# A change to a kernel

A Trainium2 kernel in raw Bass. Each change is traced through the code before it is run; then its result is given, and at the end why.

## The inputs

From the reference program:

~~~python
kernel_name = 'mk_vit_tower_d2_tok_img768_r4_24424e'
~~~

The reference program's inputs, by name, type and shape:

~~~text
x: float32 [64, 3, 64, 64]
L0_tok_ln_gamma: float32 [3840]
L0_tok_ln_beta: float32 [3840]
L0_tok_w: float32 [3840, 192]
L0_tok_b: float32 [192]
L0_attn_w_qkv: float32 [192, 576]
L0_attn_b_qkv: float32 [576]
L0_attn_scale: float32 [12]
L0_attn_w_proj: float32 [192, 192]
L0_attn_b_proj: float32 [192]
L0_ffn_gumbel_weights: float32 [3]
L0_ffn_n1l_g: float32 [192]
L0_ffn_n1l_b: float32 [192]
L0_ffn_n1s_g: float32 [192]
L0_ffn_n1s_b: float32 [192]
L0_ffn_w_qkv: float32 [192, 576]
L0_ffn_w_proj: float32 [192, 192]
L0_ffn_b_proj: float32 [192]
L0_ffn_n2l_g: float32 [192]
L0_ffn_n2l_b: float32 [192]
L0_ffn_n2s_g: float32 [192]
L0_ffn_n2s_b: float32 [192]
L0_ffn_w_fc1: float32 [192, 768]
L0_ffn_b_fc1: float32 [768]
L0_ffn_w_fc2: float32 [768, 192]
L0_ffn_b_fc2: float32 [192]
L1_attn_W_attn: float32 [576, 192]
L1_attn_W_out: float32 [192, 192]
L1_attn_lambda_q1: float32 [8]
L1_attn_lambda_k1: float32 [8]
L1_attn_lambda_q2: float32 [8]
L1_attn_lambda_k2: float32 [8]
L1_ffn_Wg: float32 [192, 4]
L1_ffn_bg: float32 [4]
L1_ffn_We: float32 [4, 192, 8]
L1_ffn_be: float32 [4, 8]
L1_ffn_W1: float32 [4, 8, 192, 768]
L1_ffn_b1: float32 [4, 8, 768]
L1_ffn_W2: float32 [4, 8, 768, 192]
L1_ffn_b2: float32 [4, 8, 192]
~~~

## The kernel

This version passes the check below. Parts that the changes do not touch are left out, as marked.

~~~python
from contextlib import ExitStack
import numpy as np
import concourse.bass as bass
from concourse import mybir
# ... lines 5 to 10 stand in the diff
SIDE = IMG // PATCH
NTOK = SIDE * SIDE
TOK = B * NTOK
T = TOK // P
TB = P // NTOK
D = 192
HC = D // 2
H, HH, HD = 12, 6, 16
HALF = TOK // 2
IB = B // 2
HID = 768
MC = HID // P
# ... lines 23 to 26 left out
KEEP = (D, D // 2, D // 3)
G, E, KG, KE = 4, 8, 2, 4
# ... lines 29 to 34 stand in the diff
             if not (i in (-1, PATCH) and j in (-1, PATCH))]
    moves = [(0, 0), (0, -1), (0, 1), (-1, 0), (1, 0)]
# ... lines 37 to 43 left out
def repeat(ap, axis, n):
    ap = ap.unsqueeze(axis)
    shape = list(ap.shape)
    shape[axis] = n
    return ap.broadcast_to(shape)
# ... lines 49 to 56 stand in the diff
                sems[name] = ctx.enter_context(nc.semaphore(name))
            return sems[name]
        ident = sb("ident", [P, P])
        ones = sb("ones", [P, P])
# ... lines 61 to 63 left out
        tri = sb("tri", [P, E * E])
# ... lines 65 to 67 left out
        minus_half = sb("minus_half", [P, T])
        rows_sb = sb("rows_sb", [1, 2048])
        cols_sb = sb("cols_sb", [HC, 24])
        b1_sb = sb("b1_sb", [P, MC])
        gum = sb("gum", [P, 5])
# ... lines 73 to 83 stand in the diff
        z = sb("z", [P, T, D])
        xn = sb("xn", [P, T, D])
        V = sb("V", [P, T, D])
        xT = sb("xT", [HC, 2, TOK])
        osb = sb("osb", [P, 2, D])
        oT = sb("oT", [HC, 2, 2, P])
# ... lines 90 to 95 stand in the diff
        cbias = sb("cbias", [P, D])
        smx = sb("smx", [HC, 2, IB])
        ssum = sb("ssum", [HC, 2, IB])
        srec = sb("srec", [HC, 2, IB])
        arena = sb("arena", [P, 24320])
        at = [0]
        def view(parts, n):
            v = arena[0:parts, at[0]:at[0] + n]
            at[0] += n
            return v
# ... lines 106 to 109 left out
        at[0] = 0
# ... lines 111 to 114 left out
        at[0] = 0
# ... lines 116 to 120 left out
        peff = [view(P, H * H) for _ in range(2)]
        oD = [view(P, D) for _ in range(2)]
# ... lines 123 to 143 stand in the diff
                gat += size
        def gview(which, part):
            return gparts[which, part]
        bank = [ctx.enter_context(nc.psum_tensor(f"bank{i}", [P, 512], F32)) for i in range(8)]
        full = [sem(f"bank{i}_full") for i in range(8)]
        free = [sem(f"bank{i}_free") for i in range(8)]
        uses, used = {}, [0] * 8
        def use(b, *key):
            uses[key] = (b, used[b])
            used[b] += 1
        def claim(*key):
            b, k = uses[key]
            if k:
                nc.tensor.wait_ge(free[b], k)
            return bank[b]
        def filled(eng, *key):
            b, k = uses[key]
            eng.wait_ge(full[b], k + 1)
            return bank[b]
        def was_read(eng, *key):
            b, k = uses[key]
            eng.wait_ge(free[b], k + 1)
        def full_of(*key):
            return full[uses[key][0]]
        def free_of(*key):
            return free[uses[key][0]]
        def plan_transposes(L):
            for n in range(2):
                for k in range(2):
                    use(2 + k, L, "xT", n, k)
# ... lines 174 to 197 left out
        for L in "AB":
# ... lines 199 to 212 left out
        for t in range(T + 1):
            if t < T:
# ... lines 215 to 236 stand in the diff
            load(sp, "const", gamma5[:], a["gamma5"])
            for c in range(FC):
                sp.dma_start(w5[:, c], a["w5"][c]).then_inc(sem(f"in_pixels{c}"), 16)
                sp.dma_start(xf[:, c], a["xf"][c]).then_inc(sem(f"in_pixels{c}"), 16)
                if c == 0:
# ... lines 242 to 244 left out
                    load(sp, "const", blockmask[:], a["blockmask"])
# ... lines 246 to 251 stand in the diff
            load(sp, "A", wout["A"][:], a["woutA"].rearrange(halves, p=HC))
# ... lines 253 to 257 left out
            for L in "BD":
                load(sp, L, weights[L][:], a[f"wqkv{L}"].rearrange(halves, p=HC))
# ... lines 260 to 277 stand in the diff
        def row(name, n=D):
            return rows_sb[0:1, ROW[name]:ROW[name] + n]
        @block.gpsimd
        def _(pool):
            step = [0]
            def link(ins):
                step[0] += 1
                ins.then_inc(sem("pool_step"), 1)
                pool.wait_ge(sem("pool_step"), step[0])
            nc.gpsimd.memset(ones[:], 1.0).then_inc(sem("ones_set"), 1)
            nc.gpsimd.memset(minus_half[:], -0.5).then_inc(sem("ones_set"), 1)
            pool.wait_ge(sem("ones_set"), 2)
            for n in range(2):
                s = slice(4 * n, 4 * n + 4)
                pool.wait_ge(sem("tokvar"), n + 1)
                nc.gpsimd.tensor_tensor(out=tokst[:, s, 3:4].rearrange("p t o -> p (t o)"), in0=tokst[:, s, 2:3].rearrange("p t o -> p (t o)"), in1=minus_half[:, s],
                                        op=ALU.pow).then_inc(sem("tokrstd"), 1)
            if True:
# ... lines 296 to 306 left out
                for dst, src in (("boutS", "boutB"), ("b2S", "b2")):
                    for c0, c1, g in ((0, KEEP[2], 4), (KEEP[2], KEEP[1], 3), (KEEP[1], D, 0)):
                        times(rows_sb[0:1, ROW[dst] + c0:ROW[dst] + c1], rows_sb[0:1, ROW[src] + c0:ROW[src] + c1], g, 0, 1)
# ... lines 310 to 324 stand in the diff
                if t >= 2:
                    pool.wait_ge(sem("D_rows"), t - 1)
# ... lines 327 to 333 stand in the diff
                act.wait_ge(sem(f"in_pixels{c}"), 32)
                nc.scalar.activation(xsq[:, c], xf[:, c], ACT.Square).then_inc(sem("squares"), 1)
            def transposed(L, affine):
                for n in range(2):
                    for k in range(2):
                        ps = filled(act, L, "xT", n, k)
                        dst = xT[:, k, n * HALF:(n + 1) * HALF]
                        if affine:
                            c = affine[n] + k
                            ins = nc.scalar.activation(dst, ps[0:HC, :], ACT.Identity, scale=cols_sb[:, c:c + 1], bias=cols_sb[:, c + 2:c + 3])
# ... lines 344 to 349 stand in the diff
                        ps = filled(act, L, "qk", n, o)
# ... lines 351 to 354 left out
                        ins.then_inc(free_of(L, "qk", n, o), 1)
                for t in range(T):
                    ps = filled(act, L, "V", t)
                    nc.scalar.activation(V[:, t, :], ps[:, 0:D], ACT.Copy).then_inc(free_of(L, "V", t), 1)
# ... lines 359 to 367 left out
                        nc.scalar.activation(p, p, ACT.Exp, scale={"A": 1.0, "B": HD ** -0.5}[L]).then_inc(sem(f"{L}_exp"), 1)
# ... lines 369 to 385 left out
            for i in (3, 2, 1, 0):
                for m in range(MC):
                    ps = filled(act, "fc1", i, m)
                    nc.scalar.activation(hT[i][:, m, :], ps[:, :], ACT.Gelu, bias=b1_sb[:, m:m + 1]).then_inc(free_of("fc1", i, m), 1)
            act.wait_ge(sem("lam_sums"), 1)
            nc.scalar.activation(lam[:, 2:4], lam[:, 0:2], ACT.Exp).then_inc(sem("lam_exp"), 1)
            transposed("D", None)
            for t in range(T):
                ps = filled(act, "D", "qk", t)
                nc.scalar.activation(qkD[:, t, :], ps[:, 0:2 * D], ACT.Copy).then_inc(free_of("D", "qk", t), 1)
                ps = filled(act, "D", "V", t)
                nc.scalar.activation(V[:, t, :], ps[:, 0:D], ACT.Copy).then_inc(free_of("D", "V", t), 1)
            for t in range(T + 3):
                if t < T:
                    act.wait_ge(sem("D_shifted"), t + 1)
                    nc.scalar.activation(scD[t % 3], scD[t % 3], ACT.Exp, scale=(HD // 2) ** -0.5).then_inc(sem("D_exp"), 1)
                if t >= 3:
                    q = t - 3
                    ps = filled(act, "D", "oT", q)
# ... lines 405 to 425 stand in the diff
            def link(ins):
                step[0] += 1
                ins.then_inc(sem("dve_step"), 1)
                dve.wait_ge(sem("dve_step"), step[0])
            tt, ts, stt = nc.vector.tensor_tensor, nc.vector.tensor_scalar, nc.vector.scalar_tensor_tensor
# ... lines 431 to 460 left out
            ln = [0]
            def layernorm(src, dst, name, ready=None):
                for n in range(2):
                    for t in range(4 * n, 4 * n + 4):
                        if ready:
                            ready(t)
                        link(nc.vector.bn_stats(out=stats[:, t, :], in_=src[:, t, :]))
                    for t in range(4 * n, 4 * n + 4):
                        ins = nc.vector.bn_aggr(out=mv[:, t, :], in_=stats[:, t, :])
                        if t < 4 * n + 3:
                            link(ins)
                        else:
                            ins.then_inc(sem("ln_stats"), 1)
                for n in range(2):
                    ln[0] += 1
                    dve.wait_ge(sem("ln_rstd"), ln[0])
                    for t in range(4 * n, 4 * n + 4):
                        ts(out=dst[:, t, :], in0=src[:, t, :], scalar1=mv[:, t, 0:1], scalar2=rstd[:, t:t + 1],
                           op0=ALU.subtract, op1=ALU.mult).then_inc(sem(f"normed_{name}"), 1)
# ... lines 480 to 525 left out
            layernorm(z, xn, "B", lambda t: dve.wait_ge(sem("normed_z"), t + 1))
# ... lines 527 to 545 left out
            link(nc.vector.memset(headfac[:], 1.0))
# ... lines 547 to 552 stand in the diff
                    q = qkD[:, t, 0:D].rearrange("p (h x) -> p h x", h=H)
# ... lines 554 to 556 left out
                    sc, mx = scD[t % 3], mxD[t % 3]
# ... lines 558 to 560 left out
                    tt(out=sc3, in0=sc3, in1=repeat(mx, 2, H), op=ALU.subtract).then_inc(sem("D_shifted"), 1)
                if 0 <= t - 1 < T:
                    q = t - 1
                    sc, mx = scD[q % 3], mxD[q % 3]
# ... lines 565 to 572 left out
                    tt(out=peff[q % 2], in0=sc[:, 0:H * H], in1=sc[:, H * H:2 * H * H], op=ALU.add).then_inc(sem("D_probs"), 1)
                if 0 <= t - 3 < T:
                    q = t - 3
                    dve.wait_ge(sem("D_weighed"), q + 1)
                    if q >= 2:
                        dve.wait_ge(full_of("D", "oT", q - 2), uses["D", "oT", q - 2][1] + 1)
                    nc.vector.reduce_sum(oD[q % 2], prodV[q % 2].rearrange("p (y x) -> p y x", x=H), AX_X).then_inc(sem("D_rows"), 1)
                if t >= 5:
# ... lines 581 to 632 stand in the diff
            pe.wait_ge(sem("ones_set"), 2)
# ... lines 634 to 653 left out
            first = range(T // 2)
# ... lines 655 to 668 left out
            def transposes(L):
                for n in range(2):
                    for k in range(2):
                        ps = claim(L, "xT", n, k)
                        for j in range(4):
                            t = 4 * n + j
                            if k == 0:
                                pe.wait_ge(sem(f"normed_{L}"), t + 1)
                            ins = nc.tensor.transpose(ps[0:HC, j * P:(j + 1) * P], xn[:, t, k * HC:(k + 1) * HC], ident[:])
                        ins.then_inc(full_of(L, "xT", n, k), 1)
# ... lines 679 to 757 left out
            for i, p0, p1, k in ((2, 0, KEEP[2], 0), (1, KEEP[2], KEEP[1], 0), (0, 0, HC, 1)):
                for m in range(MC):
                    ps = claim("fc1", i, m)
                    mm(ps[:, :], w1[p0:p1, k, m * P:(m + 1) * P], xT[p0:p1, k, HALF:TOK], start=(i == 2), stop=True, skip_group_check=(i != 2)).then_inc(full_of("fc1", i, m), 1)
            for t in range(T):
                ps = claim("fc2", t)
                col = slice((t % 4) * P, (t % 4 + 1) * P)
                if t < T // 2:
# ... lines 766 to 768 left out
                    mm(ps[:, 0:D], ones[0:1, :], row("b2"), start=False, stop=True).then_inc(full_of("fc2", t), 1)
                else:
                    mm(ps[:, 0:D], ones[0:1, :], row("b2S"), start=True, stop=False)
                    for i in (2, 1, 0):
                        for m in range(MC):
# ... lines 774 to 779 stand in the diff
            for t in range(T):
                for k in range(2):
                    was_read(pe, "D", "xT", t // 4, k)
                for name, c0, c1 in (("qk", 0, 2 * D), ("V", 2 * D, 3 * D)):
# ... lines 784 to 786 left out
                    ins.then_inc(full_of("D", name, t), 1)
            for t in range(T + 1):
                if t < T:
# ... lines 790 to 793 left out
                    ins.then_inc(full_of("D", "oT", t), 1)
                if t >= 1:
                    was_read(pe, "D", "oT", t - 1)
                    ps = claim("D", "proj", t - 1)
# ... lines 798 to 837 stand in the diff
    import concourse.bacc as bacc
# ... lines 839 to 841 left out
    order, rows = pixel_layout()
    padded = np.pad(i["x"], ((0, 0), (0, 0), (1, 1), (1, 1)))
# ... lines 844 to 851 left out
    arr = {
# ... lines 853 to 868 left out
    c = np.arange(HC)
# ... lines 870 to 875 stand in the diff
              i["L1_ffn_bg"], i["L1_ffn_be"].reshape(NE)]
# ... lines 877 to 883 left out
    for at, name in ((4, "n1l"), (8, "n1s"), (12, "n2l"), (16, "n2s")):
# ... lines 885 to 895 left out
~~~

## The check

Each version is built for the chip and then run in the instruction-level simulator with its race detector on. The run must end, and the outputs must be finite and agree with the reference within bounds. A version can fail by a data race, a semaphore race, a deadlock, NaN or inf, wrong values, a read of memory that it has not written, or a refusal by the build. The simulator fills memory that was never written with NaN and refuses most reads of bytes that still belong to an earlier tile. The race detector takes semaphore waits and drains, with what follows from them, as order. Queue order serves between TensorE's matmuls and transposes, except in the row-tile case below; on another engine it does not order a compute instruction's write after an earlier compute instruction's read, whatever the distance. It also counts as data races, when nothing orders them, two engines on one PSUM bank and 32-partition quadrant, reads included; two matmuls from different row tiles of one tiling mode into one bank and quadrant; and two Pool instructions in which different Q7 cores both read or both write the same 16 partitions, the cores being counted from each operand's start partition. A wait on an engine's compute instruction covers its earlier compute instructions. Most reads of SBUF or PSUM bytes last written under another tensor's name are refused, padding included.

## Change 1, to the kernel above

~~~diff
--- before.py
+++ after.py
@@ -5,6 +5,8 @@
 from concourse.alu_op_type import AluOpType as ALU
 ACT = mybir.ActivationFunctionType
 F32 = mybir.dt.float32
+U32 = mybir.dt.uint32
+I32 = mybir.dt.int32
 AX_X = mybir.AxisListType.X
 P = 128
 B, NCH, IMG, PATCH = 64, 3, 64, 16
@@ -29,6 +31,11 @@
 NE = G * E
 EPS_LN, EPS_GATE = 1e-5, 1e-6
 LAMBDA_INIT = 0.8 - 0.6 * float(np.exp(-0.3 * 12))
+KSEL = KG * KE
+SLOTS = TOK + P
+META = 1 + NE
+ROWN = D + META
+GROUPS = ((0, 4), (4, 8))
 NEG = -1.0e30
 def pixel_layout():
     order = [(c, i, j) for c in range(NCH) for i in range(-1, PATCH + 1) for j in range(-1, PATCH + 1)
@@ -49,8 +56,10 @@
 def vit_tower(nc, a, out):
     ctx = ExitStack()
     with ctx:
-        def sb(name, shape):
-            return ctx.enter_context(nc.sbuf_tensor(name, shape, F32))
+        def sb(name, shape, dtype=F32):
+            return ctx.enter_context(nc.sbuf_tensor(name, shape, dtype))
+        dispatch = nc.dram_tensor("dispatch", (NE * SLOTS, ROWN), F32, kind="Internal").ap()
+        summed = nc.dram_tensor("summed", (TOK + P, D), F32, kind="Internal").ap()
         sems = {}
         def sem(name):
             if name not in sems:
@@ -73,11 +82,24 @@
         lamv = sb("lamv", [P, 4, 8])
         lam = sb("lam", [P, 8])
         headfac = sb("headfac", [P, 2, H])
-        weights = {L: sb(f"wqkv{L}", [HC, 2, 3 * D]) for L in "ABD"}
+        wab = sb("wab", [HC, 2 * 2 * 3 * D])
+        weights = {L: wab[:, n * 6 * D:(n + 1) * 6 * D].rearrange("p (k n) -> p k n", k=2) for n, L in enumerate("AB")}
+        weights["D"] = sb("wqkvD", [HC, 2, 3 * D])
         wout = {L: sb(f"wout{L}", [HC, 2, D]) for L in "ABDS"}
         w1 = sb("w1", [HC, 2, HID])
         w2 = sb("w2", [P, MC, D])
-        w2s = [sb(f"w2s{i}", [P, MC, KEEP[i]]) for i in range(3)]
+        w2small = sb("w2small", [P, MC * sum(KEEP)])
+        w2s = [w2small[:, MC * sum(KEEP[:i]):MC * sum(KEEP[:i + 1])].rearrange("p (m n) -> p m n", m=MC) for i in range(3)]
+        mo_w1 = [w1, wab[:, 0:2 * HID].rearrange("p (k m) -> p k m", k=2)]
+        mo_w2 = [w2, w2small[:, 0:MC * D].rearrange("p (m d) -> p m d", m=MC)]
+        mo_b1 = [sb(f"mo_b1{u}", [P, MC]) for u in range(2)]
+        slot1 = sb("slot1", [P, NE])
+        prefix = sb("prefix", [P, P])
+        steps = sb("steps", [P, T - 1])
+        slots_u = sb("slots_u", [P, T, KSEL], U32)
+        starts = sb("starts", [P, NE + 1], I32)
+        counts = sb("counts", [P, NE], I32)
+        number_u = sb("number_u", [P, 1], U32)
         wr = sb("wr", [HC, 2, G + NE])
         b2all = sb("b2all", [NE, D])
         h = sb("h", [P, T, D])
@@ -90,6 +112,7 @@
         stats = sb("stats", [P, T, 6])
         mv = sb("mv", [P, T, 2])
         rstd = sb("rstd", [P, T])
+        numbers = sb("numbers", [P, T + 1])
         tokst = sb("tokst", [P, T, 4])
         tmpt = sb("tmpt", [P, 2, D])
         colsum = sb("colsum", [P, D])
@@ -123,21 +146,32 @@
         at[0] = 0
         hT = [view(P, MC * HALF).rearrange("p (m t) -> p m t", m=MC) for _ in range(4)]
         at[0] = 0
-        mo_w1 = [view(HC, 2 * HID).rearrange("p (k m) -> p k m", k=2) for _ in range(2)]
-        mo_w2 = [view(P, MC * D).rearrange("p (m d) -> p m d", m=MC) for _ in range(2)]
-        mo_b1 = [view(P, MC) for _ in range(2)]
-        mo_hT = view(P, MC * HALF).rearrange("p (m t) -> p m t", m=MC)
-        lgG = view(P, T * G).rearrange("p (r e) -> p r e", e=G)
-        lgE = view(P, T * NE).rearrange("p (r e) -> p r e", e=E)
-        comb = view(P, T * NE).rearrange("p (t e) -> p t e", t=T)
-        cmpa = view(P, 4 * T * NE * 2)
-        cmpb = view(P, 4 * T * NE * 2)
-        gwork = view(P, 6 * T * NE)
+        at[0] = 3072 + 4 * 2304 + 3 * 288 + 3 * 24 + 2 * 144 + 2 * 192
+        cmpa = view(P, 4 * NE * E)
+        cmpb = view(P, 4 * NE * E)
+        gwork = view(P, 2 * 4 * (G + NE) + 4 * (1 + G))
+        lgG = view(P, 4 * G).rearrange("p (r e) -> p r e", e=G)
+        lgE = view(P, 4 * NE).rearrange("p (r e) -> p r e", e=E)
+        sel = view(P, T * NE).rearrange("p (t e) -> p t e", t=T)
+        earlier = view(P, (T + 1) * NE).rearrange("p (t e) -> p t e", t=T + 1)
+        key = view(P, 4 * NE).rearrange("p (t e) -> p t e", t=4)
+        top8 = view(P, T * KSEL).rearrange("p (t k) -> p t k", t=T)
+        tiles_f = view(P, 3 * NE).rearrange("p (a e) -> p a e", a=3)
+        tilecmp = view(P, NE * (T - 1)).rearrange("p (e k) -> p e k", e=NE)
         cT = view(NE, T * P).rearrange("p (t x) -> p t x", t=T)
         y = view(P, T * D).rearrange("p (t d) -> p t d", t=T)
+        xrow = view(P, T * ROWN).rearrange("p (t n) -> p t n", t=T)
+        padrow = view(P, ROWN)
+        assert at[0] <= 24320
+        at[0] = 0
+        mo_hT = view(P, MC * P).rearrange("p (m t) -> p m t", m=MC)
+        mo_x = view(P, ROWN)
+        mo_xT = view(HC, 2 * P).rearrange("p (k t) -> p k t", k=2)
+        mo_meta = view(P, 2 * META)
+        mo_res = view(P, D)
         gparts = {}
         gat = 0
-        for which, r_, n_ in (("G", T, G), ("E", T * G, E)):
+        for which, r_, n_ in (("G", 4, G), ("E", 4 * G, E)):
             for part, size in (("sel", r_ * n_), ("d", r_ * n_), ("mx", r_)):
                 v = gwork[:, gat:gat + size]
                 gparts[which, part] = v.rearrange("p (r e) -> p r e", e=n_) if part != "mx" else v
@@ -215,22 +249,35 @@
                 use(2 + t % 2, "D", "oT", t)
             if t >= 1:
                 use(6 + t % 2, "D", "proj", t - 1)
-        plan_transposes("R")
-        for t in range(T):
-            use(4 + t % 2, "logit", t)
-        for t in range(T):
-            use(6, "cT", t)
-            use(7, "y0", t)
+            for g, (t0, t1) in enumerate(GROUPS):
+                if t != t1:
+                    continue
+                for q in range(t0, t1):
+                    use(4 + q % 2, "R", "xT", q)
+                for q in range(t0, t1):
+                    use(q % 2, "logit", q)
+                use(4, "place", g)
+                for q in range(t0, t1):
+                    use(q % 2, "cT", q)
+                    use(5, "y0", q)
+        use(4, "counts")
         moe_base = list(used)
         lots = {}
         def load(eng, lot, dst, src):
             lots[lot] = lots.get(lot, 0) + 16
             eng.dma_start(dst, src).then_inc(sem(f"in_{lot}"), 16)
-        LOT = {"const": 16 * 8, "A": 16 * 2, "B": 16 * 2, "D": 16 * 2, "mlp": 16 * 2, "small": 16 * 7,
+        LOT = {"const": 16 * 12, "A": 16 * 2, "B": 16 * 2, "D": 16 * 2, "mlp": 16 * 2, "small": 16 * 7,
                "route": 16 * 2}
         def loaded(eng, lot):
             eng.wait_ge(sem(f"in_{lot}"), LOT[lot])
         halves = "(k p) n -> p k n"
+        MAXT = KSEL * T + NE
+        ACC0 = 16
+        def load_expert(eng, u, e):
+            one = bass.ds(e, 1)
+            eng.dma_start(mo_w1[u][:], a["moe_w1"][one].rearrange("o (k p) n -> p (o k) n", p=HC)).then_inc(sem(f"in_expert{u}"), 16)
+            eng.dma_start(mo_w2[u][:], a["moe_w2"][one].rearrange("o (m p) n -> p (o m) n", p=P)).then_inc(sem(f"in_expert{u}"), 16)
+            eng.dma_start(mo_b1[u][:], a["moe_b1"][one].rearrange("o p m -> p (o m)")).then_inc(sem(f"in_expert{u}"), 16)
         block = ctx.enter_context(nc.Block())
         @block.sync
         def _(sp):
@@ -246,6 +293,10 @@
                     load(sp, "const", headmask[:], a["headmask"])
                     load(sp, "const", selfmask[:], a["selfmask"])
                     load(sp, "const", tri[:], a["tri"])
+                    load(sp, "const", slot1[:], a["slot1"])
+                    load(sp, "const", prefix[:], a["prefix"])
+                    load(sp, "const", steps[:], a["steps"])
+                    load(sp, "const", numbers[:], a["numbers"])
                     load(sp, "small", rows_sb[:], a["rows"])
                     load(sp, "small", cols_sb[:], a["cols"])
             load(sp, "A", weights["A"][:], a["wqkvA"].rearrange(halves, p=HC))
@@ -260,18 +311,32 @@
                 load(sp, L, wout[L][:], a[f"wout{L}"].rearrange(halves, p=HC))
             load(sp, "mlp", w1[:], a["w1"].rearrange(halves, p=HC))
             load(sp, "mlp", w2[:], a["w2"].rearrange("(m p) n -> p m n", p=P))
-            was_read(sp, "D", "proj", T - 1)
-            with sp.Fori(0, NE // 2) as pair:
-                e = pair * 2
-                for u in range(2):
-                    sp.wait_ge(full[1], e * 4 + (moe_base[1] + 4 * (u - 1)))
-                    sp.dma_start(mo_w1[u], a["moe_w1"][bass.ds(e + u, 1)].rearrange("o (k p) n -> p (o k) n", p=HC)).then_inc(sem(f"in_expert{u}"), 16)
-                    sp.dma_start(mo_w2[u], a["moe_w2"][bass.ds(e + u, 1)].rearrange("o (m p) n -> p (o m) n", p=P)).then_inc(sem(f"in_expert{u}"), 16)
-                    sp.dma_start(mo_b1[u], a["moe_b1"][bass.ds(e + u, 1)].rearrange("o p m -> p (o m)")).then_inc(sem(f"in_expert{u}"), 16)
+            was_read(sp, "fc2", T - 1)
+            for u in range(2):
+                load_expert(sp, u, u)
             for t in range(T):
-                sp.wait_ge(free[t % 2], moe_base[t % 2] + 4 * (NE - 1) + t // 2 + 1)
-                sp.dma_start(out[t * P:(t + 1) * P, :], y[:, t, :]).then_inc(sem("out_stored"), 16)
-            sp.wait_ge(sem("out_stored"), 16 * T)
+                was_read(sp, "y0", t)
+                sp.dma_start(summed[t * P:(t + 1) * P, :], y[:, t, :]).then_inc(sem("sums_begun"), 16)
+            sp.wait_ge(sem("table_ready"), 1)
+            sp.dma_start(summed[TOK:TOK + P, :], padrow[:, 0:D]).then_inc(sem("sums_begun"), 16)
+            with sp.Fori(0, NE) as e:
+                n = sp.value_load(counts[0:1, bass.ds(e, 1)], min_val=0, max_val=TOK)
+                sp.dma_start(dispatch[bass.ds(e * SLOTS + n, P), :], padrow).then_inc(sem("padded"), 16)
+            sp.wait_ge(sem("padded"), 16 * NE)
+            sp.wait_ge(sem("dispatched"), 16 * KSEL * T)
+            with sp.Fori(0, NE) as e:
+                first = sp.value_load(starts[0:1, bass.ds(e, 1)], min_val=0, max_val=MAXT - 1)
+                end = sp.value_load(starts[0:1, bass.ds(e + 1, 1)], min_val=1, max_val=MAXT)
+                with sp.Fori(first, end) as i:
+                    at_row = sp.snap(nc.s_assert_within(e * SLOTS + (i - first) * P, 0, NE * SLOTS - P))
+                    sp.wait_ge(sem("rows_free"), i + 1)
+                    sp.dma_start(mo_x, dispatch[bass.ds(at_row, P), :]).then_inc(sem("rows_in"), 16)
+            total = sp.value_load(starts[0:1, NE:NE + 1], min_val=1, max_val=MAXT)
+            sp.wait_ge(sem("rows_free"), total + 1)
+            sp.dma_start(mo_x, dispatch[0:P, :]).then_inc(sem("rows_in"), 16)
+            sp.wait_ge(sem("accumulated"), total * 16 + ACC0)
+            sp.dma_start(out[:, :], summed[0:TOK, :]).then_inc(sem("out_stored"), 16)
+            sp.wait_ge(sem("out_stored"), 16)
         ROW = {"tokb": 0, "bqkvA": D, "boutA": 4 * D, "boutB": 5 * D, "b2": 6 * D, "route": 7 * D,
                "boutS": 7 * D + 64, "b2S": 8 * D + 64}
         COL = {"bqkA": 0, "n1l": 4, "n1s": 8, "n2l": 12, "n2s": 16, "scaleA": 20}
@@ -310,15 +375,18 @@
                 for i in range(3):
                     nc.gpsimd.tensor_scalar(out=w2s[i][:], in0=w2[:, :, 0:KEEP[i]], scalar1=gum[:, i:i + 1], scalar2=None, op0=ALU.mult).then_inc(sem("small_weights"), 1)
             ln = [0]
-            def ln_rstd(first=0):
-                for n in range(2):
-                    s = slice(4 * n, 4 * n + 4)
-                    ln[0] += 1
-                    pool.wait_ge(sem("ln_stats"), ln[0])
-                    link(nc.gpsimd.tensor_scalar(out=rstd[:, s], in0=mv[:, s, 1:2].rearrange("p t o -> p (t o)"), scalar1=EPS_LN, scalar2=None, op0=ALU.add))
-                    nc.gpsimd.tensor_tensor(out=rstd[:, s], in0=rstd[:, s], in1=minus_half[:, s], op=ALU.pow).then_inc(sem("ln_rstd"), 1)
+            def ln_rstd(t0, t1):
+                s = slice(t0, t1)
+                ln[0] += 1
+                pool.wait_ge(sem("ln_stats"), ln[0])
+                link(nc.gpsimd.tensor_scalar(out=rstd[:, s], in0=mv[:, s, 1:2].rearrange("p t o -> p (t o)"), scalar1=EPS_LN, scalar2=None, op0=ALU.add))
+                nc.gpsimd.tensor_tensor(out=rstd[:, s], in0=rstd[:, s], in1=minus_half[:, s], op=ALU.pow).then_inc(sem("ln_rstd"), 1)
             for _ in range(5):
-                ln_rstd()
+                ln_rstd(0, 4)
+                ln_rstd(4, 8)
+            link(nc.gpsimd.memset(padrow, 0.0))
+            nc.gpsimd.tensor_copy(padrow[:, D:D + 1], numbers[:, T:T + 1]).then_inc(sem("pad_ready"), 1)
+            nc.gpsimd.tensor_copy(xrow[:, :, D:D + 1], numbers[:, 0:T].unsqueeze(2)).then_inc(sem("pad_ready"), 1)
             for t in range(T):
                 pool.wait_ge(sem("D_probs"), t + 1)
                 was_read(pool, "D", "V", t)
@@ -327,7 +395,25 @@
                 p = peff[t % 2].rearrange("p (a b) -> p a b", a=H)
                 v = V[:, t, :].rearrange("p (b x) -> p x b", x=HD)
                 nc.gpsimd.tensor_tensor(out=prodV[t % 2].rearrange("p (a x b) -> p a x b", a=H, x=HD), in0=repeat(p, 2, HD), in1=repeat(v, 1, H), op=ALU.mult).then_inc(sem("D_weighed"), 1)
-            ln_rstd()
+            pool.wait_ge(sem("pad_ready"), 2)
+            for g, (t0, t1) in enumerate(GROUPS):
+                ln_rstd(t0, t1)
+                pool.wait_ge(sem("slots_ready"), g + 1)
+                for t in range(t0, t1):
+                    for k in range(KSEL):
+                        pool.indirect_dma_start(out=dispatch, out_offset=bass.IndirectOffsetOnAxis(ap=slots_u[:, t, k:k + 1], axis=0),
+                                                in_=xrow[:, t, :], in_offset=None).then_inc(sem("dispatched"), 16)
+            pool.wait_ge(sem("table_ready"), 1)
+            total = pool.value_load(starts[0:1, NE:NE + 1], min_val=1, max_val=MAXT)
+            link(nc.gpsimd.tensor_copy(number_u[:], numbers[:, T:T + 1]))
+            pool.wait_ge(sem("sums_begun"), 16 * (T + 1))
+            pool.indirect_dma_start(out=summed, out_offset=bass.IndirectOffsetOnAxis(ap=number_u[:, 0:1], axis=0),
+                                    in_=padrow[:, 0:D], in_offset=None, compute_op=ALU.add).then_inc(sem("accumulated"), 16)
+            with pool.Fori(0, total) as i:
+                pool.wait_ge(free[0], i + (moe_base[0] + 1))
+                pool.sem_inc(sem("adding"), 1)
+                pool.indirect_dma_start(out=summed, out_offset=bass.IndirectOffsetOnAxis(ap=number_u[:, 0:1], axis=0),
+                                        in_=mo_res, in_offset=None, compute_op=ALU.add).then_inc(sem("accumulated"), 16)
         @block.scalar
         def _(act):
             for c in range(FC):
@@ -344,6 +430,14 @@
                         else:
                             ins = nc.scalar.activation(dst, ps[0:HC, :], ACT.Copy)
                         ins.then_inc(free_of(L, "xT", n, k), 1)
+            def route(g, t0, t1):
+                for t in range(t0, t1):
+                    ps = filled(act, "R", "xT", t)
+                    nc.scalar.activation(xT[:, :, t * P:(t + 1) * P], ps[0:HC, 0:2 * P].rearrange("p (k x) -> p k x", k=2), ACT.Copy).then_inc(free_of("R", "xT", t), 1)
+                act.wait_ge(sem("gate_shifted"), 2 * g + 1)
+                nc.scalar.activation(gview("G", "d"), gview("G", "d"), ACT.Exp).then_inc(sem("gate_exp"), 1)
+                act.wait_ge(sem("gate_shifted"), 2 * g + 2)
+                nc.scalar.activation(gview("E", "d"), gview("E", "d"), ACT.Exp).then_inc(sem("gate_exp"), 1)
             def attention(L):
                 for n in range(2):
                     for o in range(4):
@@ -405,21 +499,29 @@
                     if q >= 2:
                         act.wait_ge(full_of("D", "proj", q - 2), uses["D", "proj", q - 2][1] + 1)
                     nc.scalar.activation(oT[:, q % 2, :, :].rearrange("p k x -> p (k x)"), ps[0:HC, 0:2 * P], ACT.Copy).then_inc(free_of("D", "oT", q), 1)
-            transposed("R", None)
-            act.wait_ge(sem("gate_shifted"), 1)
-            nc.scalar.activation(gview("G", "d"), gview("G", "d"), ACT.Exp).then_inc(sem("gate_exp"), 1)
-            act.wait_ge(sem("gate_shifted"), 2)
-            nc.scalar.activation(gview("E", "d"), gview("E", "d"), ACT.Exp).then_inc(sem("gate_exp"), 1)
-            with act.Fori(0, NE // 2) as pair:
-                e = pair * 2
+                for g, (t0, t1) in enumerate(GROUPS):
+                    if t == min(t1 + 3, T + 2):
+                        route(g, t0, t1)
+            act.wait_ge(sem("table_ready"), 1)
+            def expert(u, e, reload):
+                loads = act.snap((e - u) * 24 + 48)
+                act.wait_ge(sem("table_ready"), 1)
+                act.wait_ge(sem(f"in_expert{u}"), loads)
+                first = act.value_load(starts[0:1, bass.ds(e, 1)], min_val=0, max_val=MAXT - 1)
+                end = act.value_load(starts[0:1, bass.ds(e + 1, 1)], min_val=1, max_val=MAXT)
+                with act.Fori(first, end) as i:
+                    act.wait_ge(full[0], i + moe_base[0])
+                    for m in range(MC):
+                        act.wait_ge(full[2 + m], i + (moe_base[2 + m] + 1))
+                        nc.scalar.activation(mo_hT[:, m, :], bank[2 + m][:, 0:P], ACT.Gelu, bias=mo_b1[u][:, m:m + 1]).then_inc(free[2 + m], 1)
+                if reload:
+                    act.wait_ge(full[0], end + moe_base[0])
+                    load_expert(act, u, e + 2)
+            with act.Fori(0, NE // 2 - 1) as pair:
                 for u in range(2):
-                    act.wait_ge(sem(f"in_expert{u}"), e * 24 + 48)
-                    for n in range(2):
-                        for m in range(MC):
-                            act.wait_ge(full[2 + m], e * 2 + (moe_base[2 + m] + 2 * u + n + 1))
-                            if m == 0:
-                                act.wait_ge(full[1], e * 4 + (moe_base[1] + 4 * u + 2 * n))
-                            nc.scalar.activation(mo_hT[:, m, :], bank[2 + m][:, :], ACT.Gelu, bias=mo_b1[u][:, m:m + 1]).then_inc(free[2 + m], 1)
+                    expert(u, pair * 2 + u, True)
+            for u in range(2):
+                expert(u, NE - 2 + u, False)
         @block.vector
         def _(dve):
             step = [0]
@@ -547,6 +649,75 @@
             link(ts(out=headfac[:, 1, :], in0=headfac[:, 1, :], scalar1=lam[:, 7:8], scalar2=None, op0=ALU.mult))
             link(ts(out=headfac[:, 0, :], in0=headfac[:, 0, :], scalar1=1.0 - LAMBDA_INIT, scalar2=None, op0=ALU.mult))
             layernorm(h, xn, "D")
+            def top_gates(which, lg, R, n, k, order):
+                a4 = cmpa[:, 0:R * n * n].rearrange("p (r a b) -> p r a b", a=n, b=n)
+                b4 = cmpb[:, 0:R * n * n].rearrange("p (r a b) -> p r a b", a=n, b=n)
+                other, own = repeat(lg, 2, n), repeat(lg, 3, n)
+                link(tt(out=a4, in0=other, in1=own, op=ALU.is_gt))
+                link(tt(out=b4, in0=other, in1=own, op=ALU.is_equal))
+                low = tri[:].rearrange("p (a b) -> p a b", b=E)[:, 0:n, 0:n]
+                link(tt(out=b4, in0=b4, in1=repeat(low, 1, R), op=ALU.mult))
+                link(tt(out=a4, in0=a4, in1=b4, op=ALU.add))
+                chosen, d, mx = gview(which, "sel"), gview(which, "d"), gview(which, "mx")
+                link(nc.vector.reduce_sum(chosen, a4, AX_X))
+                link(ts(out=chosen, in0=chosen, scalar1=float(k), scalar2=None, op0=ALU.is_lt))
+                link(nc.vector.reduce_max(mx, lg, AX_X))
+                tt(out=d, in0=lg, in1=repeat(mx, 2, n), op=ALU.subtract).then_inc(sem("gate_shifted"), 1)
+                dve.wait_ge(sem("gate_exp"), order)
+                link(tt(out=d, in0=d, in1=chosen, op=ALU.mult))
+                link(nc.vector.reduce_sum(mx, d, AX_X))
+                link(nc.vector.reciprocal(mx, mx))
+                link(tt(out=d, in0=d, in1=repeat(mx, 2, n), op=ALU.mult))
+                link(stt(out=d, in0=d, scalar=EPS_GATE, in1=d, op0=ALU.is_ge, op1=ALU.mult))
+            def route(g, t0, t1):
+                R = t1 - t0
+                if g == 0:
+                    link(nc.vector.memset(earlier[:, 0, :], 0.0))
+                for t in range(t0, t1):
+                    was_read(dve, "D", "proj", t)
+                    link(nc.vector.bn_stats(out=stats[:, t, :], in_=h[:, t, :]))
+                for t in range(t0, t1):
+                    ins = nc.vector.bn_aggr(out=mv[:, t, :], in_=stats[:, t, :])
+                    if t < t1 - 1:
+                        link(ins)
+                ins.then_inc(sem("ln_stats"), 1)
+                ln[0] += 1
+                dve.wait_ge(sem("ln_rstd"), ln[0])
+                for t in range(t0, t1):
+                    ts(out=xrow[:, t, 0:D], in0=h[:, t, :], scalar1=mv[:, t, 0:1], scalar2=rstd[:, t:t + 1],
+                       op0=ALU.subtract, op1=ALU.mult).then_inc(sem("normed_R"), 1)
+                for t in range(t0, t1):
+                    ps = filled(dve, "logit", t)
+                    nc.vector.tensor_copy(lgG[:, t - t0, :], ps[:, 0:G])
+                    nc.vector.tensor_copy(lgE[:, (t - t0) * G:(t - t0 + 1) * G, :], ps[:, G:G + NE].rearrange("p (g e) -> p g e", g=G)).then_inc(free_of("logit", t), 1)
+                was_read(dve, "logit", t1 - 2)
+                was_read(dve, "logit", t1 - 1)
+                top_gates("G", lgG, R, G, KG, 2 * g + 1)
+                top_gates("E", lgE, R * G, E, KE, 2 * g + 2)
+                for name, dst in (("sel", sel[:, t0:t1, :]), ("d", xrow[:, t0:t1, D + 1:ROWN])):
+                    for q in range(R):
+                        ins = tt(out=dst[:, q, :].rearrange("p (g e) -> p g e", g=G), in0=gview("E", name)[:, q * G:(q + 1) * G, :],
+                                 in1=repeat(gview("G", name)[:, q, :], 2, E), op=ALU.mult)
+                    link(ins)
+                for t in range(t0, t1):
+                    ins = tt(out=earlier[:, t + 1, :], in0=earlier[:, t, :], in1=sel[:, t, :], op=ALU.add)
+                    if t < t1 - 1:
+                        link(ins)
+                ins.then_inc(sem("chosen"), 1)
+                ps = filled(dve, "place", g)
+                place = ps[:, 0:R * NE].rearrange("p (t e) -> p t e", t=R)
+                tt(out=key[:, 0:R, :], in0=place, in1=repeat(slot1[:], 1, R), op=ALU.add).then_inc(free_of("place", g), 1)
+                was_read(dve, "place", g)
+                link(tt(out=key[:, 0:R, :], in0=key[:, 0:R, :], in1=sel[:, t0:t1, :], op=ALU.mult))
+                for t in range(t0, t1):
+                    ins = nc.vector.max(out=top8[:, t, :], in_=key[:, t - t0, :])
+                link(ins)
+                ts(out=slots_u[:, t0:t1, :], in0=top8[:, t0:t1, :], scalar1=1.0, scalar2=None, op0=ALU.subtract).then_inc(sem("slots_ready"), 1)
+                for t in range(t0, t1):
+                    ps = filled(dve, "cT", t)
+                    nc.vector.tensor_copy(cT[:, t, :], ps[0:NE, 0:P]).then_inc(free_of("cT", t), 1)
+                    ps = filled(dve, "y0", t)
+                    tt(out=y[:, t, :], in0=ps[:, 0:D], in1=h[:, t, :], op=ALU.add).then_inc(free_of("y0", t), 1)
             for t in range(T + 5):
                 if t < T:
                     was_read(dve, "D", "qk", t)
@@ -581,52 +752,39 @@
                     q = t - 5
                     ps = filled(dve, "D", "proj", q)
                     tt(out=h[:, q, :], in0=ps[:, 0:D], in1=h[:, q, :], op=ALU.add).then_inc(free_of("D", "proj", q), 1)
-            layernorm(h, xn, "R", lambda t: was_read(dve, "D", "proj", t))
-            for t in range(T):
-                ps = filled(dve, "logit", t)
-                link(nc.vector.tensor_copy(lgG[:, t, :], ps[:, 0:G]))
-                nc.vector.tensor_copy(comb[:, t, :], ps[:, G:G + NE]).then_inc(free_of("logit", t), 1)
-            was_read(dve, "logit", T - 2)
-            was_read(dve, "logit", T - 1)
-            link(nc.vector.tensor_copy(lgE.rearrange("p r e -> p (r e)"), comb.rearrange("p t e -> p (t e)")))
-            def top_gates(which, lg, R, n, k, order):
-                a4 = cmpa[:, 0:R * n * n].rearrange("p (r a b) -> p r a b", a=n, b=n)
-                b4 = cmpb[:, 0:R * n * n].rearrange("p (r a b) -> p r a b", a=n, b=n)
-                other, own = repeat(lg, 2, n), repeat(lg, 3, n)
-                link(tt(out=a4, in0=other, in1=own, op=ALU.is_gt))
-                link(tt(out=b4, in0=other, in1=own, op=ALU.is_equal))
-                low = tri[:].rearrange("p (a b) -> p a b", b=E)[:, 0:n, 0:n]
-                link(tt(out=b4, in0=b4, in1=repeat(low, 1, R), op=ALU.mult))
-                link(tt(out=a4, in0=a4, in1=b4, op=ALU.add))
-                sel, d, mx = gview(which, "sel"), gview(which, "d"), gview(which, "mx")
-                link(nc.vector.reduce_sum(sel, a4, AX_X))
-                link(ts(out=sel, in0=sel, scalar1=float(k), scalar2=None, op0=ALU.is_lt))
-                link(nc.vector.reduce_max(mx, lg, AX_X))
-                tt(out=d, in0=lg, in1=repeat(mx, 2, n), op=ALU.subtract).then_inc(sem("gate_shifted"), 1)
-                dve.wait_ge(sem("gate_exp"), order)
-                link(tt(out=d, in0=d, in1=sel, op=ALU.mult))
-                link(nc.vector.reduce_sum(mx, d, AX_X))
-                link(nc.vector.reciprocal(mx, mx))
-                link(tt(out=d, in0=d, in1=repeat(mx, 2, n), op=ALU.mult))
-                link(stt(out=d, in0=d, scalar=EPS_GATE, in1=d, op0=ALU.is_ge, op1=ALU.mult))
-            top_gates("G", lgG, T, G, KG, 1)
-            top_gates("E", lgE, T * G, E, KE, 2)
-            gg = gview("G", "d").rearrange("p r e -> p (r e)")
-            tt(out=comb.rearrange("p t (g e) -> p (t g) e", e=E), in0=gview("E", "d"), in1=repeat(gg, 2, E), op=ALU.mult).then_inc(sem("combined"), 1)
-            for t in range(T):
-                ps = filled(dve, "cT", t)
-                nc.vector.tensor_copy(cT[:, t, :], ps[0:NE, 0:P]).then_inc(free_of("cT", t), 1)
-                ps = filled(dve, "y0", t)
-                tt(out=y[:, t, :], in0=ps[:, 0:D], in1=h[:, t, :], op=ALU.add).then_inc(free_of("y0", t), 1)
-            was_read(dve, "y0", T - 1)
-            with dve.Fori(0, NE // 2) as pair:
-                e = pair * 2
-                for u in range(2):
-                    for t in range(T):
-                        b = t % 2
-                        dve.wait_ge(full[b], e * 4 + (moe_base[b] + 4 * u + t // 2 + 1))
-                        dve.wait_ge(free[b], e * 4 + (moe_base[b] + 4 * u + t // 2))
-                        stt(out=y[:, t, :], in0=bank[b][:, 0:D], scalar=comb[:, t, bass.ds(e + u, 1)], in1=y[:, t, :], op0=ALU.mult, op1=ALU.add).then_inc(free[b], 1)
+                for g, (t0, t1) in enumerate(GROUPS):
+                    if t == t1 + 4:
+                        route(g, t0, t1)
+            ps = filled(dve, "counts")
+            nc.vector.tensor_copy(tiles_f[:, 0, :], ps[:, 0:NE]).then_inc(free_of("counts"), 1)
+            was_read(dve, "counts")
+            link(nc.vector.tensor_copy(counts[:], tiles_f[:, 0, :]))
+            link(tt(out=tilecmp, in0=repeat(tiles_f[:, 0, :], 2, T - 1), in1=repeat(steps[:], 1, NE), op=ALU.is_gt))
+            link(nc.vector.reduce_sum(tiles_f[:, 1, :], tilecmp, AX_X))
+            link(ts(out=tiles_f[:, 1, :], in0=tiles_f[:, 1, :], scalar1=1.0, scalar2=None, op0=ALU.add))
+            link(nc.vector.tensor_tensor_scan(out=tiles_f[:, 2, :], data0=ones[:, 0:NE], data1=tiles_f[:, 1, :], initial=0.0, op0=ALU.mult, op1=ALU.add))
+            link(nc.vector.tensor_copy(starts[:, 1:NE + 1], tiles_f[:, 2, :]))
+            dve.wait_ge(sem("pad_ready"), 2)
+            nc.vector.memset(starts[:, 0:1], 0).then_inc(sem("table_ready"), 1)
+            dve.wait_ge(sem("table_ready"), 1)
+            nc.vector.memset(mo_meta, 0.0).then_inc(sem("rows_free"), 1)
+            dve.wait_ge(sem("rows_free"), 1)
+            def take_rows(i):
+                dve.wait_ge(full[1], i + (moe_base[1] + 1))
+                nc.vector.tensor_copy(mo_xT.rearrange("p k t -> p (k t)"), bank[1][0:HC, 0:2 * P]).then_inc(free[1], 1)
+                nc.vector.tensor_copy(mo_meta[:, bass.ds(i % 2 * META, META)], mo_x[:, D:ROWN]).then_inc(sem("rows_free"), 1)
+            take_rows(0)
+            with dve.Fori(0, NE) as e:
+                first = dve.value_load(starts[0:1, bass.ds(e, 1)], min_val=0, max_val=MAXT - 1)
+                end = dve.value_load(starts[0:1, bass.ds(e + 1, 1)], min_val=1, max_val=MAXT)
+                with dve.Fori(first, end) as i:
+                    take_rows(i + 1)
+                    dve.wait_ge(sem("rows_free"), i + 2)
+                    dve.wait_ge(sem("accumulated"), i * 16 + ACC0)
+                    meta = i % 2 * META
+                    nc.vector.tensor_copy(number_u[:], mo_meta[:, bass.ds(meta, 1)])
+                    dve.wait_ge(full[0], i + (moe_base[0] + 1))
+                    ts(out=mo_res, in0=bank[0][:, 0:D], scalar1=mo_meta[:, bass.ds(meta + e + 1, 1)], scalar2=None, op0=ALU.mult).then_inc(free[0], 1)
         @block.tensor
         def _(pe):
             mm = nc.tensor.matmul
@@ -774,6 +932,29 @@
                             was_read(pe, "fc1", i, m)
                             ins = mm(ps[:, 0:KEEP[i]], hT[i][:, m, col], w2s[i][:, m, :], start=False, stop=(i == 0 and m == MC - 1))
                     ins.then_inc(full_of("fc2", t), 1)
+            def route(g, t0, t1):
+                for t in range(t0, t1):
+                    pe.wait_ge(sem("normed_R"), t + 1)
+                    ps = claim("R", "xT", t)
+                    for k in range(2):
+                        ins = nc.tensor.transpose(ps[0:HC, k * P:(k + 1) * P], xrow[:, t, k * HC:(k + 1) * HC], ident[:])
+                    ins.then_inc(full_of("R", "xT", t), 1)
+                for t in range(t0, t1):
+                    was_read(pe, "R", "xT", t)
+                    ps = claim("logit", t)
+                    for k in range(2):
+                        mm(ps[:, 0:G + NE], xT[:, k, t * P:(t + 1) * P], wr[:, k, :], start=(k == 0), stop=False)
+                    mm(ps[:, 0:G + NE], ones[0:1, :], row("route", G + NE), start=False, stop=True).then_inc(full_of("logit", t), 1)
+                pe.wait_ge(sem("chosen"), g + 1)
+                ps = claim("place", g)
+                mm(ps[:, 0:(t1 - t0) * NE], ones[:], earlier[:, t0:t1, :], start=True, stop=False)
+                mm(ps[:, 0:(t1 - t0) * NE], prefix[:], sel[:, t0:t1, :], start=False, stop=True).then_inc(full_of("place", g), 1)
+                for t in range(t0, t1):
+                    ps = claim("cT", t)
+                    nc.tensor.transpose(ps[0:NE, 0:P], xrow[:, t, D + 1:ROWN], ident[:]).then_inc(full_of("cT", t), 1)
+                    was_read(pe, "cT", t)
+                    ps = claim("y0", t)
+                    mm(ps[:, 0:D], cT[:, t, :], b2all[:], start=True, stop=True).then_inc(full_of("y0", t), 1)
             transposes("D")
             loaded(pe, "D")
             W = weights["D"]
@@ -798,40 +979,41 @@
                     for k in range(2):
                         ins = mm(ps[:, 0:D], oT[:, (t - 1) % 2, k, :], wout["D"][:, k, :], start=(k == 0), stop=(k == 1))
                     ins.then_inc(full_of("D", "proj", t - 1), 1)
-            transposes("R")
-            for n in range(2):
+                for g, (t0, t1) in enumerate(GROUPS):
+                    if t == t1:
+                        route(g, t0, t1)
+            ps = claim("counts")
+            mm(ps[:, 0:NE], ones[:], earlier[:, T, :], start=True, stop=True).then_inc(full_of("counts"), 1)
+            def transpose_rows(i):
+                pe.wait_ge(sem("rows_in"), i * 16 + 16)
                 for k in range(2):
-                    was_read(pe, "R", "xT", n, k)
-            for t in range(T):
-                ps = claim("logit", t)
-                for k in range(2):
-                    mm(ps[:, 0:G + NE], xT[:, k, t * P:(t + 1) * P], wr[:, k, :], start=(k == 0), stop=False)
-                mm(ps[:, 0:G + NE], ones[0:1, :], row("route", G + NE), start=False, stop=True).then_inc(full_of("logit", t), 1)
-            pe.wait_ge(sem("combined"), 1)
-            for t in range(T):
-                ps = claim("cT", t)
-                nc.tensor.transpose(ps[0:NE, 0:P], comb[:, t, :], ident[:]).then_inc(full_of("cT", t), 1)
-                was_read(pe, "cT", t)
-                ps = claim("y0", t)
-                mm(ps[:, 0:D], cT[:, t, :], b2all[:], start=True, stop=True).then_inc(full_of("y0", t), 1)
+                    ins = nc.tensor.transpose(bank[1][0:HC, k * P:(k + 1) * P], mo_x[:, k * HC:(k + 1) * HC], ident[:])
+                ins.then_inc(full[1], 1)
+            pe.wait_ge(free[1], moe_base[1])
+            pe.wait_ge(sem("table_ready"), 1)
+            transpose_rows(0)
+            def expert(u, e):
+                loads = pe.snap((e - u) * 24 + 48)
+                pe.wait_ge(sem("table_ready"), 1)
+                pe.wait_ge(sem(f"in_expert{u}"), loads)
+                first = pe.value_load(starts[0:1, bass.ds(e, 1)], min_val=0, max_val=MAXT - 1)
+                end = pe.value_load(starts[0:1, bass.ds(e + 1, 1)], min_val=1, max_val=MAXT)
+                with pe.Fori(first, end) as i:
+                    pe.wait_ge(free[1], i + (moe_base[1] + 1))
+                    for m in range(MC):
+                        pe.wait_ge(free[2 + m], i + moe_base[2 + m])
+                        for k in range(2):
+                            ins = mm(bank[2 + m][:, 0:P], mo_w1[u][:, k, m * P:(m + 1) * P], mo_xT[:, k, :], start=(k == 0), stop=(k == 1))
+                        ins.then_inc(full[2 + m], 1)
+                    transpose_rows(i + 1)
+                    pe.wait_ge(free[0], i + moe_base[0])
+                    for m in range(MC):
+                        pe.wait_ge(free[2 + m], i + (moe_base[2 + m] + 1))
+                        ins = mm(bank[0][:, 0:D], mo_hT[:, m, :], mo_w2[u][:, m, :], start=(m == 0), stop=(m == MC - 1))
+                    ins.then_inc(full[0], 1)
             with pe.Fori(0, NE // 2) as pair:
-                e = pair * 2
                 for u in range(2):
-                    pe.wait_ge(sem(f"in_expert{u}"), e * 24 + 48)
-                    for n in range(2):
-                        for m in range(MC):
-                            pe.wait_ge(free[2 + m], e * 2 + (moe_base[2 + m] + 2 * u + n))
-                            for k in range(2):
-                                ins = mm(bank[2 + m][:, :], mo_w1[u][:, k, m * P:(m + 1) * P], xT[:, k, n * HALF:(n + 1) * HALF], start=(k == 0), stop=(k == 1))
-                            ins.then_inc(full[2 + m], 1)
-                        for j in range(4):
-                            b = j % 2
-                            pe.wait_ge(free[b], e * 4 + (moe_base[b] + 4 * u + 2 * n + j // 2))
-                            for m in range(MC):
-                                if j == 0:
-                                    pe.wait_ge(free[2 + m], e * 2 + (moe_base[2 + m] + 2 * u + n + 1))
-                                ins = mm(bank[b][:, 0:D], mo_hT[:, m, j * P:(j + 1) * P], mo_w2[u][:, m, :], start=(m == 0), stop=(m == MC - 1))
-                            ins.then_inc(full[b], 1)
+                    expert(u, pair * 2 + u)
         for k, v in lots.items():
             assert v == LOT[k], (k, v)
 def kernel(**inputs):
@@ -870,6 +1052,10 @@
     arr["headmask"] = (c[:, None] // HD == np.arange(HH)[None, :]).astype(f32)
     j = np.arange(NTOK)
     arr["selfmask"] = np.where((c % NTOK)[:, None] == j[None, :], np.where(j > 0, NEG, 0.0)[None, :], 0.0).astype(f32)
+    arr["numbers"] = (np.arange(T + 1)[None, :] * P + np.arange(P)[:, None]).astype(f32)
+    arr["slot1"] = np.tile((np.arange(NE) * SLOTS + 1.0).astype(f32)[None], (P, 1))
+    arr["prefix"] = (np.arange(P)[:, None] < np.arange(P)[None, :]).astype(f32)
+    arr["steps"] = np.tile((np.arange(1, T) * P).astype(f32)[None], (P, 1))
     arr["tri"] = np.tile((np.arange(E)[None, :] < np.arange(E)[:, None]).astype(f32).reshape(1, E * E), (P, 1))
     rowv = np.zeros((1, 2048), f32)
     pieces = [i["L0_tok_b"], i["L0_attn_b_qkv"], i["L0_attn_b_proj"], i["L0_ffn_b_proj"], i["L0_ffn_b_fc2"],
~~~

### Trace

1. The hunks in order.
 - Constants and dtypes: KSEL=8, SLOTS=1152, META=33, ROWN=225, GROUPS (0,4),(4,8).
 - `sb` takes a dtype; DRAM tensors `dispatch` and `summed` are new.
 - `wab` and `w2small` merge weights so `mo_w1[1]` and `mo_w2[1]` can alias them. New tables: slot1, prefix, steps, starts, counts, slots_u, number_u, numbers.
 - Arena views move: routing buffers start behind the D buffers, and `mo_*` starts at 0.
 - The bank plan now routes per group inside the D loop.
 - SP: four more const loads, expert loads, pad writes, row gathers, final store.
 - Pool: grouped `ln_rstd`, padrow, dispatch scatter, accumulate loop.
 - ACT: `route`, and `expert` with reloads.
 - DVE: `route`, the table, and the `take_rows` loop.
 - PE: `route`, counts, and the expert loop.
 - Host: four arrays.

2. Aliases and space. sum(KEEP)=352, so `w2small` has 2112 columns and `mo_w2[1]` uses 1152. `wab` has 2304 columns and `mo_w1[1]` uses 1536. SP overwrites them after `was_read(sp, "fc2", T - 1)`, which follows the last fc2 matmul and hence the reads of w1, w2 and w2s. The arena offset begins at 13896. Adding 1024+1024+308+16+128+256+288+128+64+96+224+1024+1536+1800+225 gives 22037, under 24320. The `mo_*` views end at 1507, inside the space of the D buffers, and their writers wait for `table_ready` or `rows_free`. SBUF growth is small.

3. Could the grouped routing deadlock? DVE reaches `route(0)` at t=8. Pool must first finish its t=7 weighing, since `ln_rstd` comes after that loop. It needs `D_probs` 8, which DVE issues at t=8 with q=7, and `D_rows` 6, issued at t=8 with q=5; both stand above the route call. ACT routes at t=7, after `D_exp` 8 and after reading oT 4, which PE issues at t=4 before its own route. For group 1, DVE is at t=12, ACT at t=10 after oT 7, and PE at t=8 after proj 7. The cycle does not form.

4. Route buffers on DVE. Group 1 rewrites lgG, lgE, gwork and key. The group 0 readers are followed by `link`, and a wait on an engine's compute instruction covers its earlier compute instructions. xrow columns 0:192 and 193:225 come from DVE and column 192 from Pool. `pad_ready` 2 and `slots_ready` order all three before the scatter.

5. Tables. Steps are 128 to 896, so tiles per expert = (number of steps below n)+1: n=0 gives 1, 128 gives 1, 129 gives 2, 1024 gives 8. Pad rows n to n+127 cover the last tile, so reads of `dispatch` find written rows. Row 0 of `summed` to row 1151 is written before the first accumulate by the `sums_begun` wait of 16*9=144. Pad numbers 1024+p are distinct within a tile. The const lot is 8+4=12 loads, as LOT states.

6. Expert reloads. ACT waits `full[0]` at `end + moe_base[0]`, so all matmuls and Gelus of expert e are complete before e+2 is loaded. The thresholds 48, 96, ... match three increments of 16 per load, and no second load of a slot begins before its predecessor is consumed. This closes.

7. The accumulate chain. Pool adds tile i after `free[0]` reaches base+i+1. DVE writes `number_u` for tile i after `accumulated` >= 16i+16, which covers the add of tile i-1 (the initial add is the first 16). So `number_u`, `mo_res` and the rows of `summed` are serialised. That respects the Trainium skill's DMA page, which warns that accumulates over the same bytes need the earlier semaphore.

8. The row pipeline for mo_x, with DVE's `rows_free`: the memset makes 1, take_rows(j) makes j+2. SP issues row load i at i+1: load 0 at 1, load 1 at 2, and the extra load at total+1. PE runs transpose_rows 0 to total and DVE runs take_rows 0 to total, so counts balance. mo_x is rewritten after both its transposes and the meta copy: take_rows waits `full[1]` before its own increment. This closes.

9. mo_meta has two slots of 33 columns. Is a slot rewritten before its last reader is known to be done? The writer is `nc.vector.tensor_copy(mo_meta[:, bass.ds(i % 2 * META, META)], mo_x[:, D:ROWN])`. The last reader is `scalar1=mo_meta[:, bass.ds(meta + e + 1, 1)]` in `ts`.
 Trip 0: take_rows(1) fills slot 1; `rows_free` 2 is awaited; `accumulated` 16; number_u copy from slot 0; `full[0]` base+1; ts(0) reads slot 0 and increments `free[0]` to base+1.
 Trip 1: take_rows(2) comes first. It waits `full[1]` >= base+3, copies mo_xT, then writes all of slot 0, columns 0:33, including the ones ts(0) reads.
 The DVE wait that would cover ts(0) is `accumulated` >= 32, since that add follows `free[0]` base+1; in trip 1 it stands after take_rows(2).

10. Does the `full[1]` wait carry ts(0) by another way? transpose_rows(2) is in PE's trip 1. Before it PE waits `free[1]` base+2 (the mo_xT copy in take_rows(1), ahead of ts(0)), the `free[2+m]` from ACT, and `rows_in` 48. That load needs SP's `rows_free` >= 3, which is the meta copy of take_rows(1), again ahead of ts(0). PE's `free[0]` wait of base+1 in trip 1 stands after transpose_rows(2). In trip 0 its `free[0]` wait is base+0. ACT waits only on `full` semaphores, which come from PE. No chain includes ts(0).

11. A middle trip i repeats this: take_rows(i+1) rewrites the slot of tile i-1, while the known progress covers ts(i-2). Total tiles are at least 32, so trip 1 always occurs. Between reader and writer stand the mo_xT copy and perhaps a register load of `starts`; neither is a wait on ts. The check states that queue order on DVE does not order a write after an earlier read, at any distance. The Trainium skill's Vector page likewise says the pipeline DRAIN is no data-visibility fence. The number_u copy of tile i-1, reading column 0 of the slot, is exposed in the same way.

12. Remaining places. mo_xT is rewritten after `full[1]`, behind PE's earlier matmuls, which complete in order. mo_hT is guarded by ACT's `full[0]` wait. Bank 0 is guarded by PE's `free[0]`, and bank 1 by `free[1]`. The added `adding` semaphore has no waiter.

13. Forecast: the two-slot mo_meta lacks an order from ts(i-1) to take_rows(i+1) on every schedule, because the `accumulated` wait falls one statement too late. Nothing met earlier was found. A data race report in the expert loop is expected.

Verdict before the run: it fails with a data race (chance of passing: 22 in 100).

### Result

The version failed with a data race.

~~~text
RaceCondition: Single-core race (core 0)
WRITE(arena) without proper synchronization with prior op READ(arena) which is DVE instruction #597, but this WRITE is only synchronized with DVE instructions through #596.
Prior Instruction I-2426 : DVE TensorCopy out=[dt.uint32@number_u_set:[[1, 128], [1, 1]]] in=[dt.float32@arena_set:R[DVE_tmp_2435][[24320, 128], [1, 1]]] 
Current Instruction I-2405 : DVE TensorCopy out=[dt.float32@arena_set:R[DVE_tmp_2416][[24320, 128], [1, 33]]] in=[dt.float32@arena_set+960:[[24320, 128], [1, 33]]]  update:S[rows_free]++1
~~~

## Trying a fix

Steps 9 to 11 found this. I-2405, the 33-column write fed from `arena_set+960`, is the `take_rows` copy; I-2426, DVE #597, is the `number_u` read. Coverage stops at #596, the preceding meta copy. `free[0]` must be awaited before the slot is refilled, leaving the add overlapped.

~~~diff
--- before.py
+++ after.py
@@ -779,4 +779,5 @@
                 end = dve.value_load(starts[0:1, bass.ds(e + 1, 1)], min_val=1, max_val=MAXT)
                 with dve.Fori(first, end) as i:
+                    dve.wait_ge(free[0], i + moe_base[0])
                     take_rows(i + 1)
                     dve.wait_ge(sem("rows_free"), i + 2)
~~~

In trip i the count `i + moe_base[0]` is reached by `ts` of tile i-1, which also covers its `number_u` copy, so both slot readers precede the refill. In trip 0 the routing reads of bank 0 already supply the base count. The awaited increment stands earlier on DVE, so no cycle forms, and the next one follows the wait. The remaining risks are one more register value on DVE and a second fault that the first hid. Chance of passing: 85 in 100.

The patched version passed the check.

The run confirms the repair under the check; the patched version was not run on a chip. The patch cures the fault by a true completion order. "`free[0]` must be awaited" is too strong: the loop's `accumulated` wait, moved above `take_rows(i + 1)`, would cover the same readers. Standing before the whole call, the new wait also holds back the `mo_xT` copy, which this fault does not require. No printed place shows the same slip.

## Why change 1 failed

The deciding rule is the check's, stated with it: DVE queue order does not order a write after an earlier read. Before the change these lines had no such pair: `comb` was last written ahead of the expert loop and only read inside it. On a chip, harm is unlikely: DVE's queue is strict FIFO, and `ts` and the `mo_xT` copy lie between. The stale data that the Trainium skill's Vector page reports come from a same-engine read after a write, which is another pair of accesses than this write after a read.

The trace in hindsight. The forecast was right. Steps 9 to 11 decided it: they ran trips 0 and 1 and followed the PE, ACT and SP chains without finding one that covers the reader. Step 11 also named the `number_u` copy, the reader in the message; step 13 named `ts`, which shares the fault. One side remark is too broad: step 10 says that ACT waits only on `full` semaphores, but it also waits on `table_ready` and `in_expert`; neither carries ts(0), so the conclusion stands. The arena sums of 13896, 22037 and 1507 recount. The patched version keeps the grouped routing, tables, reloads and accumulate chain unchanged, so the closures of steps 3 to 8 and 12 hold under the check. Steps 9 to 11 rest on printed lines only; step 2 also relies on the D buffer views and on some of the fc2 readers, and step 3 on parts of the D loops, which are left out.

To carry over. When a loop alternates two slots and fills the next one ahead, check that a wait or an explicit drain covering the last reads of the slot stands before the refill, not later in the same trip, even when reader and writer share one engine, TensorE excepted.
